# A change to a kernel

A Trainium2 kernel in raw Bass. Each change is traced through the code before it is run; then its result is given, and at the end why.

## The inputs

From the reference program:

~~~python
kernel_name = 'mk_conv_attn_hybrid_d2_conv_nchw256_r4_91917a'
~~~

The reference program's inputs, by name, type and shape:

~~~text
x: float32 [32, 64, 32, 32]
L0_conv_info_w: float32 [16, 64]
L0_conv_info_b: float32 [16]
L0_conv_mask_w: float32 [16, 64]
L0_conv_mask_b: float32 [16]
L0_conv_out_w: float32 [64, 256]
L0_conv_out_b: float32 [64]
L1_attn_Wq: float32 [64, 64]
L1_attn_Wk: float32 [64, 64]
L1_attn_Wv: float32 [64, 64]
L1_attn_Wm: float32 [64, 64]
L1_attn_W1: float32 [128, 128]
L1_attn_W2: float32 [128, 64]
L1_attn_g1: float32 [64]
L1_attn_b1: float32 [64]
L1_attn_g2: float32 [64]
L1_attn_b2: float32 [64]
L1_ffn_gate_w: float32 [64, 8]
L1_ffn_gate_b: float32 [8]
L1_ffn_W1: float32 [8, 64, 128]
L1_ffn_b1: float32 [8, 128]
L1_ffn_W2: float32 [8, 128, 64]
L1_ffn_b2: float32 [8, 64]
~~~

## The kernel

This version passes the check below. Parts that the changes do not touch are left out, as marked.

~~~python
from contextlib import ExitStack
import numpy as np
import concourse.bass as bass
from concourse import mybir
F32 = mybir.dt.float32
F32R = mybir.dt.float32r
I32 = mybir.dt.int32
ALU = mybir.AluOpType
ACT = mybir.ActivationFunctionType
AX_X = mybir.AxisListType.X
P = 128
C = 64
IMGS = 32
T = 1024
PAIRS = IMGS // 2
G = 2
GROUPS = PAIRS // G
CH = 512
NCH = T // CH
TB = T // P
IC = 16
E = 8
HD = 8
HID = 128
EP = E // 2
CH_UNITS = E * NCH
US = G * CH_UNITS
VW = P + 2
LN_EPS = 1e-5
ATT_EPS = 1e-6
LNS = 4
COLS = {}
_at = 0
for _name, _width in [
    ("wim", 64), ("ow", 2 * C), ("center", P), ("wq", P), ("wk", P), ("wv", P),
    ("wm_t", P), ("w1", HID), ("w2_t", HID), ("headmask", P), ("pairavg", P), ("ident", P),
    ("fold", C), ("w2e", E * C), ("gw", 2 * E), ("gb", 2 * TB * E), ("rank", 2 * TB * E), ("cols", 32),
]:
    COLS[_name] = (_at, _width)
    _at += _width
NW = _at
B_IM, B_OUT, G1, B1, G2, B2, B1E, B2E = 0, 1, 2, 3, 4, 5, 8, 16
NREP = 6
NSEL = 2 * EP
NORMS = 2 * TB
FAR = 1e30
HEADS = P // HD
RSQRT_GUESS = float(0x5F3759DF - 0x400000 - 0x80000000)
SCHEDULE = [
# ... lines 50 to 60 left out
CHAIN_STEPS = (1 + LNS) * 11
ROUTER_STEPS = 14
ROUTER = ("gates", "gate_exp", "choose_1", "choose_2", "gate_rows", "first_unit")
assert sum(n for _, n in SCHEDULE) == US
TAIL = sum(n for _, n in SCHEDULE[:[name for name, _ in SCHEDULE].index("first_unit")])
def build(nc, x, wpack, w1e, reps, out):
    xd = x.rearrange("(n two) c t -> n (two c) t", two=2)
    od = out.rearrange("(n two) c t -> n (two c) t", two=2)
    with ExitStack() as ctx:
        def sb(name, shape, dt=F32):
            return ctx.enter_context(nc.sbuf_tensor(name, shape, dt))
        def sem(name):
            return ctx.enter_context(nc.semaphore(name))
        def sems(name):
            return [sem(f"{name}{g}") for g in range(G)]
        W = sb("W", [P, NW])
        X = sb("X", [P, G, T])
        XB = sb("XB", [P, 2, G, T])
        XN = sb("XN", [P, G, T])
        T1 = sb("T1", [P, G, T])
        T2 = sb("T2", [P, G, T])
        BIG = sb("BIG", [P, G, 4, T])
        IM = sb("IM", [P, G, T], F32R)
        XF = sb("XF", [P, 2, G, T])
        CWB = sb("CWB", [P, G, E, T])
        RT = sb("RT", [P, G, 5 * P + NORMS])
        CWR = sb("CWR", [P, G, P])
        gates_hbm = nc.dram_tensor("gates_hbm", (G, 2 * E, T), F32).ap()
        KVM = sb("KVM", [P, G, P])
        KS = sb("KS", [P, G, HEADS])
        RZ = sb("RZ", [P, G, TB, HEADS])
        SM = sb("SM", [P, 4, G, NORMS])
        H = sb("H", [P, 2, 2, CH])
        TM = sb("TM", [P, 2, CH])
        WMC = sb("WMC", [P, P])
        W2C = sb("W2C", [P, C])
        W1G = sb("W1G", [P, HID])
        BH = sb("BH", [P, 1])
        BT = sb("BT", [P, 1])
        W1E = sb("W1E", [P, E, HID])
        B2S = sb("B2S", [P, 2, EP])
        REP = sb("REP", [P, NREP, P], F32R)
        ST = sb("ST", [P, G, 32])
        def psum(name, columns):
            return ctx.enter_context(nc.psum_tensor(name, [P, columns], F32))
        R = [psum(f"R{s}", T) for s in range(G)]
        HP = psum("HP", 2 * CH)
        YC = [psum(f"YC{k}", CH) for k in range(2)]
        def w(name, rows=slice(0, P)):
            a, n = COLS[name]
            return W[rows, a:a + n]
        def col(k, rows=slice(0, P)):
            a = COLS["cols"][0] + k
            return W[rows, a:a + 1]
        raw_reps = BIG[:, 0, 1:3, :].rearrange("p a t -> p (a t)")[:, 0:NREP * P]
        def half(c):
            return slice(c * CH, (c + 1) * CH)
        def token_blocks(c):
            return slice(c * TB // NCH, (c + 1) * TB // NCH)
        def img(k):
            return slice(k * C, (k + 1) * C)
        Q = [BIG[:, s, 0, :] for s in range(G)]
        K = [BIG[:, s, 1, :] for s in range(G)]
        V = [BIG[:, s, 2:4, :].rearrange("p a t -> p (a t)")[:, 0:TB * VW].rearrange("p (j c) -> p j c", c=VW)
             for s in range(G)]
        U = [[BIG[:, s, k, :] for k in range(2)] for s in range(G)]
        HA = [[BIG[:, s, 2 + k, :] for k in range(2)] for s in range(G)]
        w_in = sem("w_in")
        r_in = sem("r_in")
        e_in = sem("e_in")
        b_in = sem("b_in")
        act_prep = sem("act_prep")
        prep_pe = sem("prep_pe")
        prep_done = sem("prep_done")
        x_in = sems("x_in")
# ... lines 136 to 154 left out
        ln_tok = sem("ln_tok")
        ln_back = sem("ln_back")
        xb_part = sem("xb_part")
        xs_done = sem("xs_done")
        msg_norm = sem("msg_norm")
        qk_ps = sem("qk_ps")
        qk_exp = sem("qk_exp")
        qk_min = sem("qk_min")
        qk_done = sem("qk_done")
        v_ps = sem("v_ps")
        v_done = sem("v_done")
        kv_ps = sem("kv_ps")
        kv_done = sem("kv_done")
        den_ps = sem("den_ps")
        den_eps = sem("den_eps")
        den_done = sem("den_done")
        num_ps = sem("num_ps")
        msg_done = sem("msg_done")
        att_ps = sem("att_ps")
# ... lines 174 to 196 left out
        out_done = sems("out_done")
        ones_set = sem("ones_set")
        dve_prep = sem("dve_prep")
        chain = sem("chain")
        router = sem("router")
        def pieces(slots):
            return [(s, c) for s in slots for c in range(NCH)]
        PIECES = pieces(range(G))
        def nth(n, s, c=None):
            if c is None:
                return (n - 1) * G + s + 1
            return ((n - 1) * G + s) * NCH + c + 1
        LAST = NCH - 1
        def unit(u):
            return u // CH_UNITS, u // NCH % E, u % NCH
        def gt(k):
            return RT[:, :, P * k:P * k + P]
        def rows(t):
            return t.rearrange("p g (r e) -> p g r e", e=E)
        def turn(a, b, c, par, parts):
            stages, started, left = {}, None, None
            if c is not None:
                ends, left = parts(None, c, 1 - par)
                stages["finish_1"] = ends.get("finish_1")
            if b is not None:
                ends, started = parts(None, b, par)
                stages["finish_0"] = ends.get("finish_0")
                routing, _ = parts(b, None, 1 - par)
                stages.update((name, routing.get(name)) for name in ROUTER)
            if a is not None:
                dense, _ = parts(a, None, par)
                stages.update((name, f) for name, f in dense.items()
                              if name not in ROUTER and not name.startswith("finish"))
# ... lines 230 to 240 left out
        def turns(eng, parts, apart=0):
            turn(0, None, None, 0, parts)
            turn(1, 0, None, 1, parts)
            with eng.Fori(0, GROUPS // 2 - 1 - apart) as i:
                turn(i * 2 + 2, i * 2 + 1, i * 2, 0, parts)
                turn(i * 2 + 3, i * 2 + 2, i * 2 + 1, 1, parts)
            for a in range(GROUPS - 2 * apart, GROUPS):
                turn(a, a - 1, a - 2, a % 2, parts)
            turn(None, GROUPS - 1, GROUPS - 2, 0, parts)
            turn(None, None, GROUPS - 1, 1, parts)
        def exists(g):
            return not isinstance(g, int) or 0 <= g < GROUPS
        def starting(a):
            return isinstance(a, int) and a == 0
        block = ctx.enter_context(nc.Block())
        @block.sync
        def _(sp):
# ... lines 258 to 267 left out
            def parts(a, b, par):
                def attention_input():
                    for s in range(G):
                        sp.wait_ge(num_ps, nth(a + 1, s, LAST))
                        for k in range(2):
                            sp.dma_start(U[s][k][0:C, :], XN[img(k), s, :]).then_inc(u_in[s], 16)
                def next_input():
                    if isinstance(a, int) and a == GROUPS - 1:
                        return
                    for s in range(G):
                        sp.wait_ge(xs_done, nth(a + 1, s))
                        sp.dma_start(X[:, s, :], xd[a * G + G + s]).then_inc(x_in[s], 16)
                def gate_weights():
                    sp.wait_ge(cwt_done, a + 1)
                    for s in range(G):
                        sp.dma_start(gates_hbm[s].rearrange("r (j t) -> (r j) t", t=P), CWR[:, s, :]).then_inc(cw_out, 16)
                    sp.wait_ge(cw_out, (a + 1) * 16 * G)
                    spread(0)
                def spread(s):
                    for signal, experts in ((cw_first[s], slice(0, 2)), (cw_rest[s], slice(2, E))):
                        for k in range(2):
                            rows = gates_hbm[s, E * k:E * k + E, :][experts]
                            sp.dma_start(CWB[img(k), s, experts, :],
                                         rows.unsqueeze(0).broadcast_to([C, experts.stop - experts.start, T]))\
                                .then_inc(signal, 16)
                def last_weights():
                    if exists(a - 1):
                        sp.wait_ge(comb_done, a * US)
                    spread(1)
                def store(s):
                    sp.wait_ge(acc_done, b * US + (s + 1) * CH_UNITS)
                    sp.dma_start(od[b * G + s], XB[:, 1 - par, s, :]).then_inc(out_done[s], 16)
# ... lines 300 to 305 left out
        def _(pe):
# ... lines 307 to 309 left out
            mm(YC[0][:, P:P + C], w("w2_t"), w("center")[:, 0:C], start=True, stop=True)
            mm(YC[0][:, P + C:P + C + 1], w("w1"), col(B1), start=True, stop=True).then_inc(prep_pe, 1)
            def parts(a, b, par):
                def group_stats():
                    for s in range(G):
                        pe.wait_ge(gn_stat, nth(a + 1, s))
                        if exists(a - 1):
                            pe.wait_ge(lg_done, nth(a, s))
                        mm(R[s][:, 0:2], w("pairavg"), ST[:, s, 12:14], start=True, stop=True).then_inc(gn_avg, 1)
                def info_mask(s):
                    pe.wait_ge(gn_done, nth(a + 1, s))
                    for c in range(NCH):
                        mm(R[s][img(c), half(c)], w("wim"), XN[:, s, half(c)], start=True, stop=True)\
                            .then_inc(im_ps, 1)
                def replicate(n):
                    if n == 0 and starting(a):
                        pe.wait_ge(prep_done, 1)
                        pe.wait_ge(act_prep, 2)
                    for s, c in PIECES:
                        if n == 0:
                            pe.wait_ge(hl_done, nth(a + 1, s, c))
                            if exists(a - 1):
                                pe.wait_ge(cwt_done, a)
                        elif n % 3 == 1:
                            pe.wait_ge(ir_done, nth(a * 2 + n // 3 + 1, s, c))
                        else:
                            pe.wait_ge(prod_done, nth(a * 4 + (n + 1) // 3 + n // 3, s, c))
                        mm(R[s][:, half(c)], REP[:, n, :], IM[:, s, half(c)], start=True, stop=True).then_inc(rep_ps, 1)
                def conv_out():
                    for s, c in PIECES:
                        pe.wait_ge(prod_done, nth(a * 4 + 4, s, c))
                        for h in range(2):
                            for k in range(2):
                                last = mm(R[s][img(k), half(c)], w("ow")[:, C * h:C * h + C],
                                          BIG[:, s, 2 * k + h, half(c)], start=(h == 0), stop=(h == 1))
                        last.then_inc(oc_ps, 1)
                def blocks(c):
                    return range(c * TB // NCH, (c + 1) * TB // NCH)
                def tokens(s, c, src):
                    for j in blocks(c):
                        last = nc.tensor.transpose(R[s][:, P * j:P * j + P], src[:, s, P * j:P * j + P], w("ident"))
                    return last
                def centre_1():
                    for s, c in PIECES:
                        pe.wait_ge(x1_done, nth(a + 1, s, c))
                        by_token(s, c, X, w("center")).then_inc(ln_ps, 1)
                def features(k, slots=range(G)):
                    for s, c in pieces(slots):
                        pe.wait_ge(ln_tok, nth(a * LNS + k, s, c))
                        tokens(s, c, T1).then_inc(ln_back, 1)
                def query():
                    for s, c in PIECES:
                        pe.wait_ge(xb_part, nth(a + 1, s, c))
                        mm(R[s][:, half(c)], w("wq"), XN[:, s, half(c)], start=True, stop=True).then_inc(qk_ps, 1)
                def by_token(s, c, src, weights):
                    for j in blocks(c):
                        last = mm(R[s][:, P * j:P * j + P], src[:, s, P * j:P * j + P], weights,
                                  start=True, stop=True)
                    return last
                def key():
                    for s, c in PIECES:
                        pe.wait_ge(qk_done, nth(a * 2 + 1, s, c))
                        by_token(s, c, XN, w("wk")).then_inc(qk_ps, 1)
                def value():
                    for s, c in PIECES:
                        pe.wait_ge(qk_done, nth(a * 2 + 2, s, c))
                        by_token(s, c, XN, w("wv")).then_inc(v_ps, 1)
                def key_value():
                    for s in range(G):
                        pe.wait_ge(v_done, nth(a + 1, s, LAST))
                        pe.wait_ge(ones_set, nth(a + 1, s))
                        for j in range(TB):
                            last = mm(R[s][:, 0:VW], K[s][:, P * j:P * j + P], V[s][:, j, :],
                                      start=(j == 0), stop=(j == TB - 1))
                        last.then_inc(kv_ps, 1)
                def denominator():
                    for s in range(G):
                        pe.wait_ge(kv_done, nth(a + 1, s))
                        for j in range(TB):
                            last = mm(R[s][:, HEADS * j:HEADS * j + HEADS], Q[s][:, P * j:P * j + P], KS[:, s, :],
                                      start=True, stop=True)
                        last.then_inc(den_ps, 1)
                def numerator():
                    for s, c in PIECES:
                        if c == 0:
                            pe.wait_ge(den_eps, nth(a + 1, s))
                        for j in blocks(c):
                            last = mm(R[s][:, P * j:P * j + P], Q[s][:, P * j:P * j + P], KVM[:, s, :],
                                      start=True, stop=True)
                        last.then_inc(num_ps, 1)
                def attended():
                    for s, c in PIECES:
                        pe.wait_ge(msg_done, nth(a + 1, s, c))
                        tokens(s, c, T2).then_inc(att_ps, 1)
                def message():
                    for s, c in PIECES:
                        pe.wait_ge(att_done, nth(a + 1, s, c))
                        by_token(s, c, T1, WMC[:, :]).then_inc(ln_ps, 1)
                def hidden(k):
                    for s, c in PIECES:
                        if k == 0:
                            pe.wait_ge(u_in[s], a * 32 + 32)
                            pe.wait_ge(msg_norm, nth(a + 1, s, c))
                        else:
                            pe.wait_ge(h_done, nth(a * 2 + 1, s, c))
                        mm(R[s][:, half(c)], W1G[:, :], U[s][k][:, half(c)], start=True, stop=True)\
                            .then_inc(h_ps, 1)
                def hidden_out():
                    for s, c in PIECES:
                        pe.wait_ge(h_done, nth(a * 2 + 2, s, c))
                        for k in range(2):
                            last = mm(R[s][img(k), half(c)], W2C[:, :], HA[s][k][:, half(c)],
                                      start=True, stop=True)
                        last.then_inc(y2_ps, 1)
                def tokens_3():
                    for s, c in PIECES:
                        pe.wait_ge(y2_done, nth(a + 1, s, c))
                        tokens(s, c, T1).then_inc(ln_ps, 1)
                def centre_4():
                    for s, c in PIECES:
                        pe.wait_ge(x2_done, nth(a + 1, s, c))
                        by_token(s, c, XB[:, par, :, :], w("center")).then_inc(ln_ps, 1)
                def gates():
                    for s, c in PIECES:
                        pe.wait_ge(xf_done, nth(a + 1, s, c))
                        for j in blocks(c):
                            last = mm(R[s][:, 2 * E * j:2 * E * (j + 1)], XF[:, par, s, P * j:P * j + P], w("gw"),
                                      start=True, stop=True)
                        if c == LAST:
                            last.then_inc(gate_ps, 1)
                def gate_rows():
                    pe.wait_ge(cw_done, a + 1)
                    if exists(a + 1):
                        pe.wait_ge(im_act, nth(a + 2, G - 1, LAST))
                    for s in range(G):
                        last = nc.tensor.transpose(R[s][:, 0:P], RT[:, s, 0:P], w("ident"))
                    last.then_inc(cwt_ps, 1)
                def hidden_layers(g, p, u):
                    s, e, c = unit(u)
                    if u == 0:
                        if starting(g):
                            pe.wait_ge(e_in, 16)
                        pe.wait_ge(xf_done, nth(g + 1, G - 1, LAST))
                    for k in range(2):
                        last = mm(HP[:, half(k)], W1E[img(k), e, :], XF[img(k), p, s, half(c)], start=True, stop=True)
                    last.then_inc(l1_ps, 1)
                def expert(u):
                    s, e, c = unit(u)
                    pe.wait_ge(gelu_done, b * US + u + 1)
                    if u + 1 < US:
                        hidden_layers(b, 1 - par, u + 1)
                    if u >= 2 or exists(b - 1):
                        pe.wait_ge(comb_done, b * US + u - 1)
                    for k in range(2):
                        last = mm(YC[u % 2][img(k), :], w("w2e")[:, C * e:C * e + C], H[:, u % 2, k, :],
                                  start=True, stop=True)
                    last.then_inc(y_ps, 1)
                return {
                    "group_stats": group_stats, "info_mask_0": lambda: info_mask(0), "info_mask_1": lambda: info_mask(1),
                    "info_0": lambda: replicate(0), "low_0": lambda: replicate(1),
                    "high_0": lambda: replicate(2), "info_1": lambda: replicate(3),
                    "low_1": lambda: replicate(4), "high_1": lambda: replicate(5),
                    "conv_out": conv_out, "centre_1": centre_1,
                    "features_1": lambda: features(1),
                    "query": query, "key": key, "value": value, "key_value": key_value,
                    "denominator": denominator, "numerator": numerator, "attended": attended,
                    "message": message, "features_2": lambda: features(2),
                    "hidden_0": lambda: hidden(0), "hidden_1": lambda: hidden(1),
                    "hidden_out": hidden_out, "tokens_3": tokens_3,
                    "features_3": lambda: features(3), "centre_4": centre_4,
                    "features_4_0": lambda: features(4, (0,)), "features_4_1": lambda: features(4, (1,)), "gates": gates, "gate_rows": gate_rows,
                    "first_unit": lambda: hidden_layers(a, par, 0),
                }, expert
            turns(pe, parts)
        @block.scalar
        def _(act):
            f = nc.scalar.activation
            act.wait_ge(w_in, 16)
            f(BT[:, :], col(B_IM), ACT.Copy, scale=0.5).then_inc(act_prep, 1)
            act.wait_ge(r_in, 16)
            f(REP[:, :, :], raw_reps.rearrange("p (n c) -> p n c", c=P), ACT.Copy).then_inc(act_prep, 1)
            act.wait_ge(act_prep, 1)
            def parts(a, b, par):
                def info_mask(s):
                    for c in range(NCH):
                        act.wait_ge(im_ps, nth(a + 1, s, c))
                        info, mask = slice(C * c, C * c + 32), slice(C * c + 32, C * c + 64)
                        f(T1[0:32, s, half(c)], R[s][info, half(c)], ACT.Relu, bias=col(B_IM, info))
                        f(T1[32:64, s, half(c)], R[s][mask, half(c)], ACT.Tanh, bias=BT[mask, :], scale=0.5)\
                            .then_inc(im_act, 1)
                def info(k):
                    for s, c in PIECES:
                        act.wait_ge(rep_ps, nth(a * NREP + 3 * k + 1, s, c))
                        f(T2[:, s, half(c)], R[s][:, half(c)], ACT.Copy).then_inc(ir_done, 1)
                def conv_out():
                    for s, c in PIECES:
                        act.wait_ge(oc_ps, nth(a + 1, s, c))
                        f(T1[:, s, half(c)], R[s][:, half(c)], ACT.Relu, bias=col(B_OUT), scale=0.5).then_inc(oc_act, 1)
                def square(k):
                    for s, c in PIECES:
                        act.wait_ge(ln_ps, nth(a * LNS + k, s, c))
                        f(T2[:, s, half(c)], R[s][:, half(c)], ACT.Square).then_inc(ln_sq, 1)
                def features_1():
                    for s, c in PIECES:
                        act.wait_ge(ln_back, nth(a * LNS + 1, s, c))
                        f(XN[:, s, half(c)], R[s][:, half(c)], ACT.Copy)
                        if c == 0 and exists(a - 2):
                            act.wait_ge(out_done[s], a * 16 - 16)
                        f(XB[:, par, s, half(c)], R[s][:, half(c)], ACT.Identity, bias=col(B2)).then_inc(xb_part, 1)
                def message_norm():
                    for s, c in PIECES:
                        act.wait_ge(ln_back, nth(a * LNS + 2, s, c))
                        f(U[s][0][C:P, half(c)], R[s][img(0), half(c)], ACT.Copy)
                        f(U[s][1][C:P, half(c)], R[s][img(1), half(c)], ACT.Copy).then_inc(msg_norm, 1)
                def features_4(s):
                    copy_out(ln_back, a * LNS + 4, XF[:, par, :, :], xf_done, (s,))
                def copy_out(ready, n, dst, done, slots=range(G)):
                    for s, c in pieces(slots):
                        act.wait_ge(ready, nth(n, s, c))
                        f(dst[:, s, half(c)], R[s][:, half(c)], ACT.Copy).then_inc(done, 1)
                def exponential(n):
                    for s, c in PIECES:
                        act.wait_ge(qk_ps, nth(a * 2 + n, s, c))
                        f(T1[:, s, half(c)], R[s][:, half(c)], ACT.Exp).then_inc(qk_exp, 1)
                def value():
                    for s, c in PIECES:
                        act.wait_ge(v_ps, nth(a + 1, s, c))
                        f(V[s][:, token_blocks(c), 0:P], R[s][:, half(c)].rearrange("p (j c) -> p j c", c=P),
                          ACT.Copy).then_inc(v_done, 1)
                def hidden(k):
                    for s, c in PIECES:
                        act.wait_ge(h_ps, nth(a * 2 + k + 1, s, c))
                        f(HA[s][k][:, half(c)], R[s][:, half(c)], ACT.Relu, bias=BH[:, :]).then_inc(h_done, 1)
                def exponential_of_gates():
                    act.wait_ge(lg_shifted, a + 1)
                    f(gt(1), gt(0), ACT.Exp).then_inc(gate_exp, 1)
                def gelu(g, u):
                    e = unit(u)[1]
                    act.wait_ge(l1_ps, g * US + u + 1)
                    f(H[:, u % 2, :, :].rearrange("p k t -> p (k t)"), HP[:, :], ACT.Gelu, bias=col(B1E + e))\
                        .then_inc(gelu_done, 1)
                def expert(u):
                    if u + 1 < US:
                        gelu(b, u + 1)
                return {
                    "info_mask_0": lambda: info_mask(0), "info_mask_1": lambda: info_mask(1), "info_0": lambda: info(0), "info_1": lambda: info(1),
                    "conv_out": conv_out, "centre_1": lambda: square(1), "features_1": features_1,
                    "query": lambda: exponential(1), "key": lambda: exponential(2), "value": value,
                    "attended": lambda: copy_out(att_ps, a + 1, T1, att_done),
                    "message": lambda: square(2),
                    "features_2": message_norm,
                    "hidden_0": lambda: hidden(0), "hidden_1": lambda: hidden(1),
                    "hidden_out": lambda: copy_out(y2_ps, a + 1, T1, y2_done),
                    "tokens_3": lambda: square(3), "centre_4": lambda: square(4),
                    "features_4_0": lambda: features_4(0), "features_4_1": lambda: features_4(1),
                    "gate_exp": exponential_of_gates, "first_unit": lambda: gelu(a, 0),
                }, expert
            turns(act, parts)
        @block.gpsimd
        def _(pool):
            def parts(a, b, par):
                def residual():
                    for s in range(G):
                        pool.wait_ge(xb_part, nth(a + 1, s, LAST))
                        nc.gpsimd.tensor_tensor(XB[:, par, s, :], XB[:, par, s, :], X[:, s, :], ALU.add)\
                            .then_inc(xs_done, 1)
                def expert(u):
                    s, e, c = unit(u)
                    pool.wait_ge(comb_done, b * US + u + 1)
                    acc = XB[:, 1 - par, s, half(c)]
                    nc.gpsimd.tensor_tensor(acc, TM[:, u % 2, :], acc, ALU.add).then_inc(acc_done, 1)
                return {"features_1": residual}, expert
            turns(pool, parts)
        @block.vector
        def _(dve):
            v = nc.vector
            def prepare():
                dve.wait_ge(w_in, 16)
                v.tensor_scalar(W1G[:, :], w("w1"), col(G1), None, ALU.mult).then_inc(dve_prep, 1)
                dve.wait_ge(prep_pe, 1)
                v.tensor_copy(WMC[:, :], YC[0][:, 0:P]).then_inc(dve_prep, 1)
                v.tensor_copy(W2C[:, :], YC[0][:, P:P + C]).then_inc(dve_prep, 1)
                v.tensor_copy(BH[:, :], YC[0][:, P + C:P + C + 1]).then_inc(dve_prep, 1)
                dve.wait_ge(dve_prep, 4)
                v.memset(ST[:, 0, 30:31], 0.0).then_inc(prep_done, 1)
            def parts(a, b, par):
                steps = {chain: 0, router: 0}
                def link(ins, signal=chain, per_group=CHAIN_STEPS):
                    steps[signal] += 1
                    ins.then_inc(signal, 1)
                    dve.wait_ge(signal, a * per_group + steps[signal])
                def router_link(ins):
                    link(ins, router, ROUTER_STEPS)
                def rsqrt(n):
                    hz, t, y = (SM[:, k, :, 0:n] for k in (1, 2, 3))
                    link(v.tensor_scalar(y.bitcast(I32), hz.bitcast(I32), -0.5, RSQRT_GUESS, ALU.mult, ALU.add))
                    for _ in range(3):
                        link(v.tensor_tensor(t, y, y, ALU.mult))
                        link(v.tensor_tensor(t, t, hz, ALU.mult))
                        link(v.scalar_tensor_tensor(out=y, in0=t, scalar=-1.5, in1=y, op0=ALU.add, op1=ALU.mult))
                def channel_stats():
                    for s in range(G):
                        dve.wait_ge(x_in[s], a * 16 + 16)
                        for c in range(NCH):
                            ins = v.bn_stats(ST[:, s, 6 * c:6 * c + 6], X[:, s, half(c)])
                        ins.then_inc(gn_part, 1)
                    for s in range(G):
                        dve.wait_ge(gn_part, nth(a + 1, s))
                        v.memset(ST[:, s, 31:32], 0.0)
                        v.bn_aggr(ST[:, s, 12:14], ST[:, s, 0:12]).then_inc(gn_stat, 1)
                    if starting(a):
                        prepare()
                def group_stats():
# ... lines 623 to 627 left out
                    for s in range(G):
                        dve.wait_ge(gn_dev, nth(a + 1, s))
                        v.scalar_tensor_tensor(out=SM[:, 0, s, 0:1], in0=ST[:, s, 14:15], scalar=ST[:, s, 14:15],
                                               in1=R[s][:, 1:2], op0=ALU.mult, op1=ALU.add).then_inc(gn_var, 1)
                    dve.wait_ge(gn_var, nth(a + 1, G - 1))
                    link(v.tensor_scalar(SM[:, 1, :, 0:1], SM[:, 0, :, 0:1], LN_EPS, 0.5, ALU.add, ALU.mult))
                    rsqrt(1)
                def group_norm():
                    for s in range(G):
                        if exists(a - 1):
                            dve.wait_ge(u_in[s], a * 32)
                        v.tensor_scalar(XN[:, s, :], X[:, s, :], R[s][:, 0:1], SM[:, 3, s, 0:1],
                                        ALU.subtract, ALU.mult).then_inc(gn_done, 1)
                def info_mask(s):
                    for c in range(NCH):
                        dve.wait_ge(im_act, nth(a + 1, s, c))
                        high = IM[0:C, s, half(c)]
                        v.tensor_copy(high, T1[0:C, s, half(c)]).then_inc(hl_high, 1)
                        dve.wait_ge(hl_high, nth(a + 1, s, c))
                        v.tensor_tensor(IM[C:P, s, half(c)], T1[0:C, s, half(c)], high.bitcast(F32),
                                        ALU.subtract).then_inc(hl_done, 1)
                def product(k, h):
                    for s, c in PIECES:
                        if h == 0:
                            dve.wait_ge(ir_done, nth(a * 2 + k + 1, s, c))
                        dve.wait_ge(rep_ps, nth(a * NREP + 3 * k + h + 2, s, c))
                        v.scalar_tensor_tensor(out=BIG[:, s, 2 * k + h, half(c)], in0=R[s][:, half(c)], scalar=1.0,
                                               in1=T2[:, s, half(c)], op0=ALU.add, op1=ALU.mult)\
                            .then_inc(prod_done, 1)
                def conv_out():
                    for s, c in PIECES:
                        dve.wait_ge(oc_act, nth(a + 1, s, c))
                        v.tensor_tensor(X[:, s, half(c)], X[:, s, half(c)], T1[:, s, half(c)], ALU.add)\
                            .then_inc(x1_done, 1)
                        if c == LAST:
                            v.memset(V[s][:, :, P:VW], 1.0).then_inc(ones_set, 1)
                def norms(t):
                    return t.rearrange("p (n c) -> p n c", c=C)
                def some_norms(c):
                    return slice(c * NORMS // NCH, (c + 1) * NORMS // NCH)
                def squares(k):
                    for s, c in PIECES:
                        dve.wait_ge(ln_sq, nth(a * LNS + k, s, c))
                        v.reduce_sum(SM[:, 0, s, some_norms(c)], norms(T2[:, s, half(c)]), AX_X).then_inc(ln_stat, 1)
                def rstd(k):
                    dve.wait_ge(ln_stat, nth(a * LNS + k, G - 1, LAST))
                    link(v.tensor_scalar(SM[:, 1, :, :], SM[:, 0, :, :], 0.5 / C, 0.5 * LN_EPS,
                                         ALU.mult, ALU.add))
                    rsqrt(NORMS)
                def scale(s):
                    for c in range(NCH):
                        v.tensor_tensor(norms(T1[:, s, half(c)]), norms(R[s][:, half(c)]),
                                        SM[:, 3, s, some_norms(c)].unsqueeze(2)
                                        .broadcast_to([P, NORMS // NCH, C]), ALU.mult).then_inc(ln_tok, 1)
                def elu_plus_one(n, dst):
                    for s, c in PIECES:
                        dve.wait_ge(qk_exp, nth(a * 2 + n, s, c))
                        v.tensor_scalar(T1[:, s, half(c)], T1[:, s, half(c)], 1.0, None, ALU.min).then_inc(qk_min, 1)
                    for s, c in PIECES:
                        dve.wait_ge(qk_min, nth(a * 2 + n, s, c))
                        v.scalar_tensor_tensor(out=dst[s][:, half(c)], in0=R[s][:, half(c)], scalar=0.0, in1=T1[:, s, half(c)],
                                               op0=ALU.max, op1=ALU.add).then_inc(qk_done, 1)
                def key_value():
                    for s in range(G):
                        dve.wait_ge(kv_ps, nth(a + 1, s))
                        v.tensor_tensor(KVM[:, s, :], R[s][:, 0:P], w("headmask"), ALU.mult)
                        v.tensor_scalar(KS[:, s, :], w("headmask").rearrange("p (h d) -> p h d", d=HD)[:, :, 0],
                                        R[s][:, P:P + 1], None, ALU.mult)\
                            .then_inc(kv_done, 1)
                def denominator():
                    for s in range(G):
                        dve.wait_ge(den_ps, nth(a + 1, s))
                        v.tensor_scalar(RZ[:, s, :, :], R[s][:, 0:TB * HEADS].rearrange("p (j h) -> p j h", h=HEADS),
                                        ATT_EPS, None, ALU.add).then_inc(den_eps, 1)
                    for s in range(G):
                        dve.wait_ge(den_eps, nth(a + 1, s))
                        v.reciprocal(RZ[:, s, :, :], RZ[:, s, :, :]).then_inc(den_done, 1)
                def numerator():
                    for s, c in PIECES:
                        if c == 0:
                            dve.wait_ge(den_done, nth(a + 1, s))
                        dve.wait_ge(num_ps, nth(a + 1, s, c))
                        v.tensor_tensor(T2[:, s, half(c)].rearrange("p (h d) -> p h d", d=HD),
                                        R[s][:, half(c)].rearrange("p (h d) -> p h d", d=HD),
                                        RZ[:, s, token_blocks(c), :].rearrange("p j h -> p (j h)").unsqueeze(2)
                                        .broadcast_to([P, TB * HEADS // NCH, HD]), ALU.mult).then_inc(msg_done, 1)
                def features_3():
                    for s, c in PIECES:
                        if c == 0:
                            dve.wait_ge(xs_done, nth(a + 1, s))
                        dve.wait_ge(ln_back, nth(a * LNS + 3, s, c))
                        v.scalar_tensor_tensor(out=XB[:, par, s, half(c)], in0=R[s][:, half(c)], scalar=col(G2),
                                               in1=XB[:, par, s, half(c)], op0=ALU.mult, op1=ALU.add)\
                            .then_inc(x2_done, 1)
                best = RT[:, :, 5 * P:5 * P + NORMS]
                def per_token(t):
                    return t.unsqueeze(3).broadcast_to([P, G, 2 * TB, E])
                def first_largest(values, chosen):
                    router_link(v.scalar_tensor_tensor(out=chosen, in0=values, scalar=0.0, op0=ALU.is_equal, op1=ALU.mult,
                                                in1=w("rank").unsqueeze(1).broadcast_to([P, G, P])))
                    router_link(v.reduce_max(best, rows(chosen), AX_X))
                    router_link(v.tensor_tensor(rows(chosen), rows(chosen), per_token(best), ALU.is_equal))
                def below_largest(t):
                    router_link(v.reduce_max(best, rows(t), AX_X))
                    return v.tensor_tensor(rows(t), rows(t), per_token(best), ALU.subtract)
                def gates():
                    for s in range(G):
                        dve.wait_ge(gate_ps, nth(a + 1, s))
                        v.tensor_tensor(RT[:, s, 0:P], R[s][:, 0:P], w("gb"), ALU.add).then_inc(lg_done, 1)
                    dve.wait_ge(lg_done, nth(a + 1, G - 1))
                    below_largest(gt(0)).then_inc(lg_shifted, 1)
                def choose_1():
                    dve.wait_ge(lg_shifted, a + 1)
                    first_largest(gt(0), gt(2))
                    router_link(v.scalar_tensor_tensor(out=gt(3), in0=gt(2), scalar=-FAR, in1=gt(0),
                                                op0=ALU.mult, op1=ALU.add))
# ... lines 744 to 759 left out
                def gate_rows():
                    assert steps[router] == ROUTER_STEPS
                    dve.wait_ge(cwt_ps, a + 1)
                    for s in range(G):
                        if exists(a - 1):
                            dve.wait_ge(cw_out, a * 16 * G)
                        ins = v.tensor_copy(CWR[:, s, :], R[s][:, 0:P])
                    ins.then_inc(cwt_done, 1)
                def expert(u):
                    s, e, c = unit(u)
                    if u == 0 and starting(b):
                        dve.wait_ge(b_in, 64)
                    if u >= 2 or exists(b - 1):
                        dve.wait_ge(acc_done, b * US + u - 1)
                    dve.wait_ge(y_ps, b * US + u + 1)
                    if e < 3 and e != 1 and c == 0:
                        dve.wait_ge(cw_rest[s] if e else cw_first[s], b * 32 + 32)
                    v.scalar_tensor_tensor(out=TM[:, u % 2, :], in0=YC[u % 2][:, :], scalar=B2S[:, e % 2, e // 2:e // 2 + 1], in1=CWB[:, s, e, half(c)],
                                           op0=ALU.add, op1=ALU.mult).then_inc(comb_done, 1)
                return {
                    "channel_stats": channel_stats, "group_stats": group_stats, "group_norm": group_norm,
                    "info_mask_0": lambda: info_mask(0), "info_mask_1": lambda: info_mask(1),
                    "low_0": lambda: product(0, 0), "high_0": lambda: product(0, 1),
                    "low_1": lambda: product(1, 0), "high_1": lambda: product(1, 1),
                    "conv_out": conv_out,
                    "centre_1": lambda: squares(1), "rstd_1": lambda: rstd(1), "norm_1_0": lambda: scale(0), "norm_1_1": lambda: scale(1),
                    "query": lambda: elu_plus_one(1, Q), "key": lambda: elu_plus_one(2, K),
                    "key_value": key_value, "denominator": denominator, "numerator": numerator,
                    "message": lambda: squares(2), "rstd_2": lambda: rstd(2), "norm_2_0": lambda: scale(0), "norm_2_1": lambda: scale(1),
                    "tokens_3": lambda: squares(3), "rstd_3": lambda: rstd(3), "norm_3_0": lambda: scale(0), "norm_3_1": lambda: scale(1),
                    "features_3": features_3,
                    "centre_4": lambda: squares(4), "rstd_4": lambda: rstd(4), "norm_4_0": lambda: scale(0), "norm_4_1": lambda: scale(1),
                    "gates": gates,
                    "choose_1": choose_1, "choose_2": choose_2, "gate_rows": gate_rows,
                }, expert
            turns(dve, parts)
def kernel(**inputs):
# ... lines 797 to 800 left out
    def put(name, a, rows=0, at=0):
        a = np.atleast_2d(a)
        c = COLS[name][0] + at
        wp[rows:rows + a.shape[0], c:c + a.shape[1]] = a
    info, mask, ow = f("L0_conv_info_w"), f("L0_conv_mask_w"), f("L0_conv_out_w")
# ... lines 806 to 834 left out
    put("gb", np.broadcast_to(np.tile(f("L1_ffn_gate_b"), 2 * TB), (P, 2 * TB * E)))
    put("rank", np.broadcast_to(np.tile(np.arange(E, 0, -1, dtype=np.float32), 2 * TB), (P, 2 * TB * E)))
# ... lines 837 to 855 left out
    aps = [nc.dram_tensor(n, a.shape, F32, kind="ExternalInput").ap() for n, a in arrays.items()]
    out = nc.dram_tensor("out", (IMGS, C, T), F32, kind="ExternalOutput").ap()
# ... lines 858 to 861 left out
~~~

## The check

Each version is built for the chip and then run in the instruction-level simulator with its race detector on. The run must end, and the outputs must be finite and agree with the reference within bounds. A version can fail by a data race, a semaphore race, a deadlock, NaN or inf, wrong values, a read of memory that it has not written, or a refusal by the build. The simulator fills memory that was never written with NaN and refuses most reads of bytes that still belong to an earlier tile. The race detector takes semaphore waits and drains, with what follows from them, as order. Queue order serves between TensorE's matmuls and transposes, except in the row-tile case below; on another engine it does not order a compute instruction's write after an earlier compute instruction's read, whatever the distance. It also counts as data races, when nothing orders them, two engines on one PSUM bank and 32-partition quadrant, reads included; two matmuls from different row tiles of one tiling mode into one bank and quadrant; and two Pool instructions in which different Q7 cores both read or both write the same 16 partitions, the cores being counted from each operand's start partition. A wait on an engine's compute instruction covers its earlier compute instructions. Most reads of SBUF or PSUM bytes last written under another tensor's name are refused, padding included.

## Change 1, to the kernel above

~~~diff
--- before.py
+++ after.py
@@ -25,7 +25,7 @@
 EP = E // 2
 CH_UNITS = E * NCH
 US = G * CH_UNITS
-VW = P + 2
+VW = C + 2
 LN_EPS = 1e-5
 ATT_EPS = 1e-6
 LNS = 4
@@ -121,8 +121,16 @@
             return slice(k * C, (k + 1) * C)
         Q = [BIG[:, s, 0, :] for s in range(G)]
         K = [BIG[:, s, 1, :] for s in range(G)]
-        V = [BIG[:, s, 2:4, :].rearrange("p a t -> p (a t)")[:, 0:TB * VW].rearrange("p (j c) -> p j c", c=VW)
+        V = [BIG[:, s, 2:4, :].rearrange("p a t -> p (a t)")[:, 0:TB * 2 * VW].rearrange("p (j k c) -> p j k c", k=2, c=VW)
              for s in range(G)]
+        KEYS, VALUES = 0, 1
+        def keyval_ps_view(s, which):
+            return R[s][:, :].rearrange("p (k n t) -> p n k t", k=2, n=2)[:, which, :, :]
+        def by_image(t):
+            return t.rearrange("p (k t) -> p k t", k=2)
+        def keys_of_block(s, j, k):
+            first = CH * (j // (TB // NCH)) + CH // 2 * k + C * (j % (TB // NCH))
+            return K[s][:, first:first + C]
         U = [[BIG[:, s, k, :] for k in range(2)] for s in range(G)]
         HA = [[BIG[:, s, 2 + k, :] for k in range(2)] for s in range(G)]
         w_in = sem("w_in")
@@ -161,7 +169,10 @@
         qk_exp = sem("qk_exp")
         qk_min = sem("qk_min")
         qk_done = sem("qk_done")
-        v_ps = sem("v_ps")
+        keyval_ps = sem("keyval_ps")
+        k_exp = sem("k_exp")
+        k_min = sem("k_min")
+        k_done = sem("k_done")
         v_done = sem("v_done")
         kv_ps = sem("kv_ps")
         kv_done = sem("kv_done")
@@ -206,6 +217,8 @@
             if c is None:
                 return (n - 1) * G + s + 1
             return ((n - 1) * G + s) * NCH + c + 1
+        def chunkwise(n, s, c):
+            return ((n - 1) * NCH + c) * G + s + 1
         LAST = NCH - 1
         def unit(u):
             return u // CH_UNITS, u // NCH % E, u % NCH
@@ -366,21 +379,30 @@
                         last = mm(R[s][:, P * j:P * j + P], src[:, s, P * j:P * j + P], weights,
                                   start=True, stop=True)
                     return last
-                def key():
-                    for s, c in PIECES:
-                        pe.wait_ge(qk_done, nth(a * 2 + 1, s, c))
-                        by_token(s, c, XN, w("wk")).then_inc(qk_ps, 1)
-                def value():
-                    for s, c in PIECES:
-                        pe.wait_ge(qk_done, nth(a * 2 + 2, s, c))
-                        by_token(s, c, XN, w("wv")).then_inc(v_ps, 1)
+                def keys_values(c):
+                    a0, n0 = COLS["wk"]
+                    weights = W[:, a0:a0 + 2 * n0].rearrange("p (n k c) -> p n k c", n=2, k=2)
+                    for s in range(G):
+                        if c == 0:
+                            pe.wait_ge(qk_done, nth(a + 1, s, LAST))
+                        else:
+                            pe.wait_ge(k_done, chunkwise(a + 1, s, c - 1))
+                            pe.wait_ge(v_done, chunkwise(a + 1, s, c - 1))
+                        for i, j in enumerate(blocks(c)):
+                            for k in range(2):
+                                last = mm(R[s][:, half(k)].rearrange("p (n t) -> p n t", n=2)[:, :, C * i:C * i + C],
+                                          XN[img(k), s, P * j:P * j + P], weights[img(k), :, k, :],
+                                          start=True, stop=True)
+                        last.then_inc(keyval_ps, 1)
                 def key_value():
                     for s in range(G):
-                        pe.wait_ge(v_done, nth(a + 1, s, LAST))
+                        pe.wait_ge(k_done, chunkwise(a + 1, s, LAST))
+                        pe.wait_ge(v_done, chunkwise(a + 1, s, LAST))
                         pe.wait_ge(ones_set, nth(a + 1, s))
                         for j in range(TB):
-                            last = mm(R[s][:, 0:VW], K[s][:, P * j:P * j + P], V[s][:, j, :],
-                                      start=(j == 0), stop=(j == TB - 1))
+                            for k in range(2):
+                                last = mm(R[s][img(k), 0:C + 1], keys_of_block(s, j, k), V[s][:, j, k, 0:C + 1],
+                                          start=(j == 0), stop=(j == TB - 1))
                         last.then_inc(kv_ps, 1)
                 def denominator():
                     for s in range(G):
@@ -471,7 +493,7 @@
                     "low_1": lambda: replicate(4), "high_1": lambda: replicate(5),
                     "conv_out": conv_out, "centre_1": centre_1,
                     "features_1": lambda: features(1),
-                    "query": query, "key": key, "value": value, "key_value": key_value,
+                    "query": query, "key": lambda: keys_values(0), "value": lambda: keys_values(1), "key_value": key_value,
                     "denominator": denominator, "numerator": numerator, "attended": attended,
                     "message": message, "features_2": lambda: features(2),
                     "hidden_0": lambda: hidden(0), "hidden_1": lambda: hidden(1),
@@ -527,14 +549,16 @@
                     for s, c in pieces(slots):
                         act.wait_ge(ready, nth(n, s, c))
                         f(dst[:, s, half(c)], R[s][:, half(c)], ACT.Copy).then_inc(done, 1)
-                def exponential(n):
-                    for s, c in PIECES:
-                        act.wait_ge(qk_ps, nth(a * 2 + n, s, c))
+                def query():
+                    for s, c in PIECES:
+                        act.wait_ge(qk_ps, nth(a + 1, s, c))
                         f(T1[:, s, half(c)], R[s][:, half(c)], ACT.Exp).then_inc(qk_exp, 1)
-                def value():
-                    for s, c in PIECES:
-                        act.wait_ge(v_ps, nth(a + 1, s, c))
-                        f(V[s][:, token_blocks(c), 0:P], R[s][:, half(c)].rearrange("p (j c) -> p j c", c=P),
+                def keys_values(c):
+                    for s in range(G):
+                        act.wait_ge(keyval_ps, chunkwise(a + 1, s, c))
+                        f(by_image(T1[:, s, half(c)]), keyval_ps_view(s, KEYS), ACT.Exp).then_inc(k_exp, 1)
+                        f(V[s][:, token_blocks(c), :, 0:C].rearrange("p j k c -> p k j c"),
+                          keyval_ps_view(s, VALUES).rearrange("p k (j c) -> p k j c", c=C),
                           ACT.Copy).then_inc(v_done, 1)
                 def hidden(k):
                     for s, c in PIECES:
@@ -554,7 +578,7 @@
                 return {
                     "info_mask_0": lambda: info_mask(0), "info_mask_1": lambda: info_mask(1), "info_0": lambda: info(0), "info_1": lambda: info(1),
                     "conv_out": conv_out, "centre_1": lambda: square(1), "features_1": features_1,
-                    "query": lambda: exponential(1), "key": lambda: exponential(2), "value": value,
+                    "query": query, "key": lambda: keys_values(0), "value": lambda: keys_values(1),
                     "attended": lambda: copy_out(att_ps, a + 1, T1, att_done),
                     "message": lambda: square(2),
                     "features_2": message_norm,
@@ -660,7 +684,7 @@
                         v.tensor_tensor(X[:, s, half(c)], X[:, s, half(c)], T1[:, s, half(c)], ALU.add)\
                             .then_inc(x1_done, 1)
                         if c == LAST:
-                            v.memset(V[s][:, :, P:VW], 1.0).then_inc(ones_set, 1)
+                            v.memset(V[s][:, :, :, C:VW], 1.0).then_inc(ones_set, 1)
                 def norms(t):
                     return t.rearrange("p (n c) -> p n c", c=C)
                 def some_norms(c):
@@ -679,20 +703,30 @@
                         v.tensor_tensor(norms(T1[:, s, half(c)]), norms(R[s][:, half(c)]),
                                         SM[:, 3, s, some_norms(c)].unsqueeze(2)
                                         .broadcast_to([P, NORMS // NCH, C]), ALU.mult).then_inc(ln_tok, 1)
-                def elu_plus_one(n, dst):
-                    for s, c in PIECES:
-                        dve.wait_ge(qk_exp, nth(a * 2 + n, s, c))
+                def query():
+                    for s, c in PIECES:
+                        dve.wait_ge(qk_exp, nth(a + 1, s, c))
                         v.tensor_scalar(T1[:, s, half(c)], T1[:, s, half(c)], 1.0, None, ALU.min).then_inc(qk_min, 1)
                     for s, c in PIECES:
-                        dve.wait_ge(qk_min, nth(a * 2 + n, s, c))
-                        v.scalar_tensor_tensor(out=dst[s][:, half(c)], in0=R[s][:, half(c)], scalar=0.0, in1=T1[:, s, half(c)],
+                        dve.wait_ge(qk_min, nth(a + 1, s, c))
+                        v.scalar_tensor_tensor(out=Q[s][:, half(c)], in0=R[s][:, half(c)], scalar=0.0, in1=T1[:, s, half(c)],
                                                op0=ALU.max, op1=ALU.add).then_inc(qk_done, 1)
+                def keys(c):
+                    for s in range(G):
+                        dve.wait_ge(k_exp, chunkwise(a + 1, s, c))
+                        v.tensor_scalar(T1[:, s, half(c)], T1[:, s, half(c)], 1.0, None, ALU.min).then_inc(k_min, 1)
+                    for s in range(G):
+                        dve.wait_ge(k_min, chunkwise(a + 1, s, c))
+                        v.scalar_tensor_tensor(out=by_image(K[s][:, half(c)]), in0=keyval_ps_view(s, KEYS), scalar=0.0,
+                                               in1=by_image(T1[:, s, half(c)]),
+                                               op0=ALU.max, op1=ALU.add).then_inc(k_done, 1)
                 def key_value():
                     for s in range(G):
                         dve.wait_ge(kv_ps, nth(a + 1, s))
-                        v.tensor_tensor(KVM[:, s, :], R[s][:, 0:P], w("headmask"), ALU.mult)
+                        v.tensor_tensor(KVM[:, s, :].rearrange("p (k c) -> p k c", k=2), R[s][:, 0:C].unsqueeze(1).broadcast_to([P, 2, C]),
+                                        w("headmask").rearrange("p (k c) -> p k c", k=2), ALU.mult)
                         v.tensor_scalar(KS[:, s, :], w("headmask").rearrange("p (h d) -> p h d", d=HD)[:, :, 0],
-                                        R[s][:, P:P + 1], None, ALU.mult)\
+                                        R[s][:, C:C + 1], None, ALU.mult)\
                             .then_inc(kv_done, 1)
                 def denominator():
                     for s in range(G):
@@ -783,7 +817,7 @@
                     "low_1": lambda: product(1, 0), "high_1": lambda: product(1, 1),
                     "conv_out": conv_out,
                     "centre_1": lambda: squares(1), "rstd_1": lambda: rstd(1), "norm_1_0": lambda: scale(0), "norm_1_1": lambda: scale(1),
-                    "query": lambda: elu_plus_one(1, Q), "key": lambda: elu_plus_one(2, K),
+                    "query": query, "key": lambda: keys(0), "value": lambda: keys(1),
                     "key_value": key_value, "denominator": denominator, "numerator": numerator,
                     "message": lambda: squares(2), "rstd_2": lambda: rstd(2), "norm_2_0": lambda: scale(0), "norm_2_1": lambda: scale(1),
                     "tokens_3": lambda: squares(3), "rstd_3": lambda: rstd(3), "norm_3_0": lambda: scale(0), "norm_3_1": lambda: scale(1),
~~~

### Trace

1. Hunks in order.
- `VW = C + 2`: 66 instead of 130.
- `V` becomes `[P, TB, 2, VW]` in `BIG[:, s, 2:4, :]`; new views `keyval_ps_view`, `by_image`, `keys_of_block`.
- Semaphores: `v_ps` removed; `keyval_ps`, `k_exp`, `k_min`, `k_done` added; `v_done` kept.
- `chunkwise(n, s, c)`: count with c outer, s inner.
- PE: `keys_values(c)` replaces `key` and `value`, with 64-row matmuls into both banks of `R[s]`; `key_value` writes `R[s][img(k), 0:C + 1]`.
- PE stage table: "key" is chunk 0, "value" is chunk 1.
- ACT: `query` counts `qk_ps` once per group; `keys_values(c)` issues Exp on the KEYS view, then Copy on the VALUES view.
- ACT stage table changed to match.
- DVE: the ones memset moves to `V[s][:, :, :, C:VW]`.
- DVE: `query`, a new `keys(c)`, and `key_value` reading `R[s][:, 0:C]` and column `C`.
- DVE stage table changed to match.

2. Layout of `R[s]`. It is `[128, 1024]` fp32, 4 KiB per partition, two banks: `half(0)` and `half(1)`. The matmul output is `R[s][:, half(k)].rearrange("p (n t) -> p n t", n=2)[:, :, C * i:C * i + C]`. For image k and block i the keys land at 512k + 64i and the values at 512k + 256 + 64i. For i = 3, k = 1 that is 704..767 and 960..1023. Each output holds 128 columns within one bank. Bank k thus holds the keys and values of image k on all 128 partitions. `keyval_ps_view` splits "(k n t)" with t = 256: KEYS is columns 0..255 and 512..767, VALUES is 256..511 and 768..1023. Each view touches both banks and all four quadrants.

3. Row tiles in `keys_values`. k = 0 reads `XN[0:64]` and `weights[0:64]`; k = 1 reads partitions 64..127. These are different row tiles. Do two of them write one bank? k = 0 writes only `half(0)` and k = 1 only `half(1)`, for every i and c. `R[0]` and `R[1]` are separate tensors of two banks each. The index `half(k)` keeps the row tiles apart. In `key_value` both operands cover 128 partitions, so one row tile serves both k.

4. Counts. `keyval_ps`, `k_exp`, `k_min`, `k_done` and `v_done` rise once per (c, s), c outer, four times per group. For a = 0, `chunkwise(1, s, c)` gives 1, 2 for c = 0 and 3, 4 for c = 1. For a = 3 it gives 13..16; for a = 7, 29..32. These match issue order on each single producer. `qk_ps`, `qk_exp`, `qk_min` and `qk_done` now rise only in `query`, four per group, and the waits are `nth(a + 1, s, c)`: 1..4 for a = 0. `qk_done` at `nth(1, s, LAST)` is 2 for s = 0 and 4 for s = 1. The order of stages comes from `SCHEDULE` and part of `turn`, which are left out. The stage names are unchanged, and no printed wait asks for a count that is never reached.

5. PE overwriting `R[s]`. For c = 0 it waits on `qk_done` for chunk LAST, which follows both DVE reads of the query in slot s, and through `qk_exp` both ACT reads. For c = 1 it waits on `k_done` and `v_done` of chunk 0. `key_value` waits on both for chunk 1. Every PE write therefore follows the last ACT and DVE read of that slot.

6. ACT and DVE on `R[s]`, with a = 0, c = 0. ACT runs `act.wait_ge(keyval_ps, 1)`, Exp on KEYS of `R[0]` (`k_exp` = 1), Copy on VALUES of `R[0]` (`v_done` = 1), then the wait for 2, Exp on `R[1]` (`k_exp` = 2), and Copy on `R[1]` (`v_done` = 2). DVE runs: wait `k_exp` ≥ 1, min on `T1[:, 0]`, wait `k_exp` ≥ 2, min on `T1[:, 1]`, wait `k_min` ≥ 1, read KEYS of `R[0]`, wait `k_min` ≥ 2, read KEYS of `R[1]`. Is each DVE read of KEYS ordered against the ACT Copy of VALUES in the same banks?

7. Slot 0. The DVE read of `R[0]` comes after `dve.wait_ge(k_exp, 2)`. That increment belongs to the Exp of slot 1, which ACT issues after the Copy of slot 0. A wait on an engine's compute instruction covers its earlier compute instructions, so the Copy from `R[0]` is ordered before the DVE read.

8. Slot 1. The latest ACT event that DVE has seen is `k_exp` = 2, the Exp of slot 1. The Copy `keyval_ps_view(s, VALUES)` of slot 1 is issued after that Exp and raises only `v_done`. `keys(c)` has no wait on `v_done`; `k_min` is DVE's own. In the other direction the Copy has no wait of its own, and its `keyval_ps` wait precedes anything DVE does here. So `scalar_tensor_tensor(... in0=keyval_ps_view(s, KEYS) ...)` reads columns 0..255 and 512..767 of `R[1]` while ACT may read 256..511 and 768..1023: the same two banks, all four quadrants. The Trainium skill, page "PSUM — Partial Sum Buffer", states that a ScalarE read and a VectorE read on one bank and quadrant collide even at disjoint columns. The check counts this pair as a data race, reads included. The pair recurs for c = 1 (`k_exp` = 4, `v_done` = 4) and in every group.

9. How was this pair kept apart before? The removed `value` on PE waited on `qk_done` at `nth(a * 2 + 2, s, c)`, and the ACT Copy waited on `v_ps`. That chain put the Copy after the DVE key read. Both waits left with the removed blocks, and nothing replaces them for slot 1.

10. SBUF writes. The ACT Exp into `T1[:, s, half(c)]` follows DVE's query reads through `qk_done` and `keyval_ps`. `V` takes 8 × 2 × 66 = 1056 of 2048 elements. The Copy writes columns 0..63 of each 66, and the memset writes 64 and 65; `ones_set` and `v_done` precede the matmul's read of 0..64. `K[s]` is laid out as 512c + 256k + 64i. `keys_of_block` gives 0 for j = 0, k = 0; 512 + 256 + 64 = 832 for j = 5, k = 1; and 960 for j = 7, k = 1. All agree with `by_image`.

11. `key_value` accumulation. Both groups open in bank 0 with `start` at j = 0; k = 0 covers quadrants 0 and 1, k = 1 covers quadrants 2 and 3. The PSUM page states that groups in different quadrants of one bank are independent. DVE reads columns 0..63 and 64, all written. Broadcasting over k and multiplying by `headmask` restores the block-diagonal `KVM`.

12. Operands. `wk` and `wv` are adjacent in `COLS`, so `weights[img(k), :, k, :]` picks the diagonal 64 × 64 block of each. The packing in `kernel` is left out. Each DVE instruction has at most one PSUM tensor input, PSUM accesses are fp32, and each access pattern has at most three free dims. `XN[img(k)]` and `weights[img(k)]` start on the same partition, 0 or 64. No allocation grows.

13. Weighing. Counts, layouts, row tiles and accumulation close. One fault stands: the unordered ACT Copy and DVE read on both banks of `R[1]` in step 8. It rests on missing order rather than timing, so it holds on every schedule, first at group 0, stage "key". The forecast is a data race reported as a PSUM bank conflict.

Verdict before the run: it fails with a data race (chance of passing: 4 in 100).

### Result

The version failed with a data race.

~~~text
PsumBankConflict: PSUM bank conflict (core 0): DVE READ(R1) and the earlier Activation READ(R1) both use PSUM bank 2, partitions 0-31, and nothing orders them: the earlier instruction is Activation instruction #42 and engine DVE is only synchronized with Activation instructions through #41.
Prior Instruction I-3346 : ACT Activation out=[dt.float32@BIG_set+6144:[[8192, 128], [66, 2], [132, 4], [1, 64]]] in=[dt.float32@R1_set+256:[[1024, 128], [512, 2], [1, 256]], 0, 1, 0] func=ActivationFunctionType.Copy  update:S[v_done]++1
Current Instruction I-5234 : DVE TensorScalarPtr wait:S[k_min]>=2 out=[dt.float32@BIG_set+5120:[[8192, 128], [1, 512]]] in=[dt.float32@R1_set:[[1024, 128], [512, 2], [1, 256]], 0, dt.float32@T1_set+1024:[[2048, 128], [1, 512]]] op0=AluOpType.max reverse0=False op1=AluOpType.add reverse1=False apply_transpose=False is_tensor_scalar_addr=False is_scalar_tensor_tensor=True is_tensor_tensor_scan=False negate_second_output=False  update:S[k_done]++1
~~~

## Trying a fix

Step 8 found it: Activation #42 is slot 1's chunk 0 Copy from `R1_set+256`, raising `v_done`; DVE, at `k_min` ≥ 2, has seen Activation only through #41, its Exp. A repair can supply that Copy's completion before the key read; waiting on `v_done` there covers every slot.

~~~diff
--- before.py
+++ after.py
@@ -718,4 +718,5 @@
                     for s in range(G):
                         dve.wait_ge(k_min, chunkwise(a + 1, s, c))
+                        dve.wait_ge(v_done, chunkwise(a + 1, s, c))
                         v.scalar_tensor_tensor(out=by_image(K[s][:, half(c)]), in0=keyval_ps_view(s, KEYS), scalar=0.0,
                                                in1=by_image(T1[:, s, half(c)]),
~~~

For chunk 0 of group 0, DVE waits for `v_done` 1 and 2, for chunk 1 for 3 and 4, exactly the Copies of the same slots. Each Copy needs only `keyval_ps`, so no cycle arises within a chunk, and PE already separates chunks through `k_done` and `v_done`. No memory or semaphore is added. The remaining risk is a second fault that the early stop hid, in the new layouts or left-out lines; the recounted layouts and orders make that modest. Chance of passing: 90 in 100.

The patched version passed the check.

The run confirms the `v_done` wait as the cure: it orders the Copy of VALUES before the DVE read of KEYS on `R[1]`, and no second fault showed; the patched version was not run on a chip. For slot 0 the wait adds no order, since `k_exp` already covers that Copy. It gives up the overlap of those two reads in slot 1, which was the fault itself.

## Why change 1 failed

Rule, from the check and the Trainium skill page "PSUM — Partial Sum Buffer": two engines on one PSUM bank and 32-partition quadrant need order, reads included, even at disjoint columns. Before the change, `value` on PE waited on `qk_done` after the key read, and the ACT Copy waited on `v_ps`. A chip would be harmed when the two reads overlap: that page states that such reads raise `PSUM_COLLISION` and mostly return wrong data.

The trace in hindsight. Step 8 decided it, with step 7 on why slot 0 is covered and step 9 on the lost order. Step 4 left the stage order to the unprinted `SCHEDULE` and part of `turn`, and step 12 left the weight packing to the unprinted `kernel`; both said so. The patched version differs from the failing one by one wait, and its pass settles for the simulator the counts, row tiles, layouts, accumulation and operand checks of steps 3 to 5 and 10 to 12. The trace named no second fault, and none appeared.

To carry over. When a change lets two engines access one PSUM bank and 32-partition quadrant, reads and disjoint columns included, check for every slot, the last of the loop above all, that the two accesses are ordered; a wait on an earlier ACT instruction does not cover the one issued after it.
